# A change to a kernel

A Trainium2 kernel in raw Bass. Each change is traced through the code before it is run; then its result is given, and at the end why.

## The inputs

From the reference program:

~~~python
kernel_name = 'mk_adaln_ffn_d1_seqx_r8_2e0ff6'
~~~

The reference program's inputs, by name, type and shape:

~~~text
x: float32 [128, 32, 512]
itok_B_3_7: int32 [128]
L0_cond_A: float32 [8, 512, 16]
L0_cond_B: float32 [8, 16, 512]
L0_ffn_gate_w: int32 [1376, 512]
L0_ffn_gate_s: float32 [1376, 1]
L0_ffn_up_w: int32 [1376, 512]
L0_ffn_up_s: float32 [1376, 1]
L0_ffn_down_w: int32 [512, 1376]
L0_ffn_down_s: float32 [512, 1]
~~~

## The kernel

This version passes the check below.

~~~python
from contextlib import ExitStack
import numpy as np
import concourse.bass as bass
from concourse import mybir
F32 = mybir.dt.float32
F32R = mybir.dt.float32r
BF16 = mybir.dt.bfloat16
I32 = mybir.dt.int32
ALU = mybir.AluOpType
ACT = mybir.ActivationFunctionType
AX = mybir.AxisListType
P = 128
NB, TOK, D = 128, 32, 512
NA, R = 8, 16
F = 1376
HALVES, SLOTS = 2, 4
TERMS = 4
PER = 8
NG = NB // PER
GT = PER * TOK
TILES = GT // P
TB = P // TOK
DC = D // P
CW = 512
CHUNKS = [(c, min(CW, F - c)) for c in range(0, F, CW)]
NC = len(CHUNKS)
BLOCKS = [(f, min(P, F - f)) for f in range(0, F, P)]
SB = CW // GT
NS = -(-len(BLOCKS) // SB)
AGW = 2 * F
WARMUP = 10
UNROLL = 4
IOTA, BNUM, IDENT, ADAPTER, WHI, WLO, SELHI, SELLO = 0, 1, 2, 3, 4, 5, 6, 7
NCONST = SELLO + 1
NSEL = NCONST - WHI
def blocks_of(width):
    return [(o, min(P, width - o)) for o in range(0, width, P)]
def constants():
    k = np.zeros((P, NCONST * P), np.float32)
    def put(n, m):
        k[:, n * P:(n + 1) * P] = m
    put(IDENT, np.eye(P))
    src = np.arange(P)
    half, slot, rank = src // (SLOTS * R), src // R % SLOTS, src % R
    dst = np.arange(P)
    dhalf, term, drank = dst // (TERMS * R), dst // R % TERMS, dst % R
    same = (half[:, None] == dhalf) & (rank[:, None] == drank)
    put(WHI, same & (term % 2 == 0))
    put(WLO, same & (term % 2 == 1))
    put(SELHI, same & (slot[:, None] == 0) & (term // 2 == 0))
    put(SELLO, same & (slot[:, None] == 0) & (term // 2 == 1))
    put(IOTA, np.arange(P)[None, :])
    put(BNUM, np.arange(P)[:, None])
    put(ADAPTER, (src // R)[:, None])
    return k.astype(mybir.dt.np(BF16))
def reached(engine, sem, count):
    if not isinstance(count, int) or count > 0:
        engine.wait_ge(sem, count)
def over_groups(engine, group):
    for k in range(UNROLL):
        group(0, 0, k)
    with engine.Fori(1, NG // UNROLL - 1) as turn:
        base = engine.snap(turn * UNROLL)
        steps = engine.snap(turn * (UNROLL * NS))
        for k in range(UNROLL):
            group(base, steps, k)
    for k in range(UNROLL):
        group(NG - UNROLL, (NG - UNROLL) * NS, k)
def program(nc, x, ids, lora_a, lora_b, gate_w, gate_s, up_w, up_s, down_w, down_s, consts, out):
    with ExitStack() as ctx:
        def sb(name, shape, dt):
            return ctx.enter_context(nc.sbuf_tensor(name, shape, dt))
        def sem(name):
            return ctx.enter_context(nc.semaphore(name))
        kb = sb("consts_bf", [P, NCONST * P], BF16)
        kf = sb("consts_f32", [P, WHI * P], F32)
        kr = sb("selectors", [P, NSEL * P], F32R)
        ident_bf = kb[:, IDENT * P:(IDENT + 1) * P]
        iota = kf[:, IOTA * P:(IOTA + 1) * P]
        batch_no = kf[:, BNUM * P:(BNUM + 1) * P]
        ident = kf[:, IDENT * P:(IDENT + 1) * P]
        adapter_of_row = kf[:, ADAPTER * P:ADAPTER * P + 1]
        def selector(n):
            return kr[:, (n - WHI) * P:(n - WHI + 1) * P]
        ids_col = sb("ids_col", [P, 1], I32)
        ids_row = sb("ids_row", [P, NB], I32)
        slot_col = sb("slot_col", [P, 1], I32)
        slot_row = sb("slot_row", [P, NB], I32)
        key_col = sb("key_col", [P, 1], F32)
        key_row = sb("key_row", [P, NB], F32)
        before = sb("before", [P, NB], F32)
        place = sb("place", [P, 1], F32)
        ids_f = sb("ids_f", [P, 1], F32)
        permute = sb("permute", [P, NB], F32)
        ids_wide = sb("ids_wide", [P, P], F32)
        order = sb("order", [1, NB], I32)
        sorted_ids = sb("sorted_ids", [P, NB], I32)
        routes = sb("routes", [1, NG, 2], I32)
        slots_wide = sb("slots_wide", [P, NB], I32)
        slot_mask = sb("slot_mask", [P, SLOTS, NB], F32)
        adapter_mask = sb("adapter_mask", [P, NB], F32)
        a_f = sb("a_f", [P, NA, DC * R], F32)
        a_hi = sb("a_hi", [P, DC, P], F32R)
        a_lo = sb("a_lo", [P, DC, P], F32R)
        b_nat = sb("b_nat", [P, D], F32)
        bt = sb("bt", [P, DC, P], F32)
        down_scale = sb("down_scale", [P, D], F32)
        NBF = 5
        w_bf = sb("w_bf", [P, NBF, 4 * D], BF16)
        gt = sb("gt", [P, 2, DC, CW], F32R)
        ag_hi = sb("ag_hi", [P, AGW], F32R)
        ag_lo = sb("ag_lo", [P, AGW], F32R)
        ag_all = sb("ag_all", [P, SLOTS * AGW], F32R)
        down_t = sb("down_t", [P, len(blocks_of(F)), D], F32R)
        ag_cur = [ag_hi, ag_lo]
        x_in = sb("x_in", [P, UNROLL * TILES, D], F32)
        xt = sb("xt", [P, DC, GT], F32)
        um = sb("um", [P, GT], F32)
        u_hi = sb("u_hi", [P, GT], F32R)
        u_lo = sb("u_lo", [P, GT], F32R)
        w = sb("w", [P, 2, GT], F32R)
        w_slot = sb("w_slot", [P, 2, SLOTS, GT], F32R)
        silu = sb("silu", [P, 2, CW], F32)
        h = sb("h", [P, 2, CW], F32)
        h_hi = sb("h_hi", [P, 2, CW], F32R)
        h_lo = sb("h_lo", [P, 2, CW], F32R)
        Y_RING = 2 * TILES
        y = sb("y", [P, Y_RING, D], F32)
        ag = h
        scales = y
        bank = [ctx.enter_context(nc.psum_tensor(f"bank{n}", [P, CW], F32)) for n in range(8)]
        gate_ps, up_ps = [bank[0], bank[2]], [bank[1], bank[3]]
        y_ps = [bank[4], bank[5]]
        xt_ps, u_ps, w_ps = [bank[6], bank[7]], bank[6][:, 0:GT], bank[7][:, 0:GT]
        wt_ps = [bank[m][:, 0:CW // 2].bitcast(BF16) for m in (0, 1, 2, 4)]
        ag_ps = bank[3]
        sel_ps = [bank[5], bank[7]]
        sort_ps = bank[7]
        first_w_ps = bank[6][:, GT:2 * GT]
        warm = sb("warm", [P, CW], BF16)
        warm_ready = sem("warm_ready")
        table_in = sem("table_in")
        sort_consts_in = sem("sort_consts_in")
        consts_in, ids_in, a_in, b_in = sem("consts_in"), sem("ids_in"), sem("a_in"), sem("b_in")
        scales_in, down_scale_in = [sem(f"scales_in{n}") for n in range(2 * NC)], sem("down_scale_in")
        NW = 2 * NC + DC
        w_in = [sem(f"w_in{n}") for n in range(NW)]
        sort_step, consts_ready = sem("sort_step"), sem("consts_ready")
        permute_ready, sorted_ready, order_ready = sem("permute_ready"), sem("sorted_ready"), sem("order_ready")
        bt_ready, bt_copied = sem("bt_ready"), sem("bt_copied")
        a_split = sem("a_split")
        wt_ready, wt_copied = sem("wt_ready"), [sem("wt_copied_dve"), sem("wt_copied_act")]
        ag_ready, ag_scaled, ag_hi_ready, ag_lo_ready = sem("ag_ready"), sem("ag_scaled"), sem("ag_hi_ready"), sem("ag_lo_ready")
        sel_ready, sel_copied = sem("sel_ready"), [sem("sel_copied_dve"), sem("sel_copied_act")]
        slots_in = sem("slots_in")
        x_loaded = [sem(f"x_loaded{k}") for k in range(UNROLL * TILES)]
        ag_in = [sem("ag_in0"), sem("ag_in1")]
        xt_ready, xt_copied = sem("xt_ready"), sem("xt_copied")
        u_ready, um_ready, u_hi_ready, u_split = sem("u_ready"), sem("um_ready"), sem("u_hi_ready"), sem("u_split")
        w_ready, w_copied = sem("w_ready"), sem("w_copied")
        parts_ready = sem("parts_ready")
        gu_ready, silu_ready, h_ready = sem("gu_ready"), sem("silu_ready"), sem("h_ready")
        hi_ready, lo_ready = sem("hi_ready"), sem("lo_ready")
        down_done, y_scaled, res_ready = sem("down_done"), sem("y_scaled"), sem("res_ready")
        last_res_ready = sem("last_res_ready")
        y_stored = [sem(f"y_stored{n}") for n in range(Y_RING)]
        SLOT_DMAS = (SLOTS - 1) * HALVES * TERMS
        def ag_columns(n):
            f0, width = CHUNKS[n // 2]
            return slice(n % 2 * F + f0, n % 2 * F + f0 + width)
        def step_blocks(c):
            return [(b, c * SB + b, BLOCKS[c * SB + b][1]) for b in range(min(SB, len(BLOCKS) - c * SB))]
        def used(buffer, par, c):
            blocks = step_blocks(c)
            return buffer[0:blocks[0][2], par, 0:len(blocks) * GT]
        def used_ps(ps, c):
            blocks = step_blocks(c)
            return ps[0:blocks[0][2], 0:len(blocks) * GT]
        def w_block(n):
            if n < 2 * NC:
                return D, blocks_of(CHUNKS[n // 2][1])
            return F, [(0, P)]
        def w_parts(n):
            width, tiles = w_block(n)
            full = sum(size == P for _, size in tiles)
            parts = [(P, 0, full * width)]
            if full < len(tiles):
                parts.append((tiles[-1][1], full * width, width))
            return parts
        ROUNDS = range(-1, 2 * NC)
        IN_ROUND = {n: [n + 1] for n in range(-1, 2 * NC - 1)} | {2 * NC - 1: []}
        for n in range(DC):
            IN_ROUND[2 * NC - 3 + min(n, 2)].append(2 * NC + n)
        WT_RING = len(wt_ps)
        WT = []
        WT_ROUND, WT_END = {}, {}
        for n in ROUNDS:
            start = len(WT)
            for b in IN_ROUND[n]:
                WT += [(b, q) for q in range(DC if b < 2 * NC else NC)]
                WT_END[b] = len(WT)
            WT_ROUND[n] = range(start, min(start + WT_RING, len(WT))), range(min(start + WT_RING, len(WT)), len(WT))
        DEAL = (1, 1, 1, 1) + (0, 1, 1, 0, 1, 1, 0, 1) * 4
        SEL_DEAL = (0, 1, 0, 1, 1, 0)
        U_STEP, W_STEP = 3, 4
        FRONT = 3
        def dealt(m):
            return DEAL[m]
        def copied_by(engine_no, count):
            return sum(dealt(m) == engine_no for m in range(count))
        def sel_copied_by(engine_no, count):
            return sum(e == engine_no for e in SEL_DEAL[:count])
        block = ctx.enter_context(nc.Block())
        @block.sync
        def _(sp):
            sp.dma_start(ids_row[:, :], ids.rearrange("(o b) -> o b", o=1).to_broadcast([P, NB])).then_inc(ids_in, 16)
            sp.dma_start(ids_col[:, :], ids.rearrange("(b o) -> b o", o=1)).then_inc(ids_in, 16)
            sp.dma_start(kb[:, 0:WHI * P], consts[:, 0:WHI * P]).then_inc(sort_consts_in, 16)
            sp.dma_start(a_f[:, :, :], lora_a.rearrange("i (p c) r -> p i (c r)", c=DC)).then_inc(a_in, 16)
            sp.dma_start(kb[:, WHI * P:NCONST * P], consts[:, WHI * P:NCONST * P]).then_inc(consts_in, 16)
            def load_scales(n):
                (f0, width), src = CHUNKS[n // 2], gate_s if n % 2 == 0 else up_s
                if n >= Y_RING:
                    sp.wait_ge(ag_scaled, n - Y_RING + 1)
                sp.dma_start(scales[:, n % Y_RING, 0:width], src[f0:f0 + width, :].rearrange("f o -> o f").to_broadcast([P, width]))\
                  .then_inc(scales_in[n], 16)
            load_scales(0)
            rows_in = x.rearrange("b n d -> (b n) d")
            rows_out = out.rearrange("b n d -> (b n) d")
            held = {use: [sp.alloc_register(f"{use}{j}") for j in range(TB)] for use in ("loaded_batch", "stored_batch")}
            copied_slot = sp.alloc_register("copied_slot")
            def batches_of(tile, use):
                sp.load(held[use], order[0:1, bass.ds(tile * TB, TB)])
                return [sp.snap(r, min_val=0, max_val=NB - 1) for r in held[use]]
            def load_x(base, k, ahead):
                for t in range(TILES):
                    slot = (k + ahead) % UNROLL * TILES + t
                    tile = (base + (k + ahead)) * TILES + t
                    batches = batches_of(tile, "loaded_batch")
                    if not isinstance(tile, int) or tile >= UNROLL * TILES:
                        sp.wait_ge(res_ready, tile - (UNROLL * TILES - 1))
                    for j, b in enumerate(batches):
                        sp.dma_start(x_in[j * TOK:(j + 1) * TOK, slot, :], rows_in[bass.ds(b * TOK, TOK), :]).then_inc(x_loaded[slot], 16)
            def store_y(base, k, back, last=False):
                for t in range(TILES):
                    tile = (base + (k - back)) * TILES + t
                    slot = (k - back) % 2 * TILES + t
                    batches = batches_of(tile, "stored_batch")
                    if last:
                        sp.wait_ge(last_res_ready, t + 1)
                    else:
                        sp.wait_ge(res_ready, tile + 1)
                    for j, b in enumerate(batches):
                        sp.dma_start(rows_out[bass.ds(b * TOK, TOK), :], y[j * TOK:(j + 1) * TOK, slot, :]).then_inc(y_stored[slot], 16)
            sp.wait_ge(w_in[0], 16 * len(w_parts(0)))
            load_scales(1)
            sp.dma_start(b_nat[:, :], lora_b.rearrange("i r d -> (i r) d")).then_inc(b_in, 16)
            load_scales(2)
            sp.wait_ge(order_ready, 1)
            for k in range(UNROLL - 1):
                load_x(0, 0, k)
                if k < 2:
                    load_scales(k + 3)
            load_scales(2 * NC - 1)
            sp.dma_start(down_scale[:, :], down_s.rearrange("d o -> o d").to_broadcast([P, D])).then_inc(down_scale_in, 16)
            def copy_slot(base, steps, k):
                g, par = base + (k + 1), (k + 1) % 2
                sp.load([copied_slot], routes[0:1, bass.ds(g, 1), 0:1])
                slot = sp.snap(copied_slot, min_val=0, max_val=SLOTS - 1)
                sp.wait_ge(gu_ready, steps + k * NS)
                if isinstance(g, int) and g == 2:
                    sp.wait_ge(slots_in, 16 * SLOT_DMAS)
                    sp.wait_ge(sel_ready, 2 * NC)
                sp.dma_start(ag_cur[par][:, :].bitcast(F32), ag_all[:, bass.ds(slot * AGW, AGW)].bitcast(F32)).then_inc(ag_in[par], 16)
            def fill_slots():
                sp.wait_ge(ag_hi_ready, 2 * NC)
                sp.wait_ge(ag_lo_ready, 2 * NC)
                for s in range(1, SLOTS):
                    for half in range(HALVES):
                        src = (half * SLOTS + s) * R
                        for term in range(TERMS):
                            dst = (half * TERMS + term) * R
                            part = ag_hi if term // 2 == 0 else ag_lo
                            sp.dma_start(ag_all[dst:dst + R, s * AGW:(s + 1) * AGW].bitcast(F32),
                                         part[src:src + R, :].bitcast(F32)).then_inc(slots_in, 16)
            def group(base, steps, k):
                first = isinstance(base, int) and base + k == 0
                if not first:
                    store_y(base, k, 1)
                if not (isinstance(base, int) and base + k + UNROLL - 1 >= NG):
                    load_x(base, k, UNROLL - 1)
                if first:
                    fill_slots()
                elif not (isinstance(base, int) and base + k + 1 >= NG):
                    copy_slot(base, steps, k)
            over_groups(sp, group)
            store_y(NG - UNROLL, UNROLL - 1, 0, last=True)
            for slot in range(Y_RING):
                sp.wait_ge(y_stored[slot], 16 * TB * NG // 2)
        @block.gpsimd
        def _(pool):
            for n in range(NW):
                if n >= NBF:
                    pool.wait_ge(wt_ready, WT_END[n - NBF])
                if n < 2 * NC:
                    src = gate_w if n % 2 == 0 else up_w
                    f0 = CHUNKS[n // 2][0]
                    for rows, c0, cols in w_parts(n):
                        r0, tiles = f0 + c0 // D * P, cols // D
                        pool.dma_start(w_bf[0:rows, n % NBF, c0:c0 + cols].rearrange("p (t d) -> p t d", t=tiles),
                                       src[r0:r0 + rows * tiles, :].rearrange("(t p) d -> p t d", t=tiles)).then_inc(w_in[n], 16)
                else:
                    r0 = (n - 2 * NC) * P
                    pool.dma_start(w_bf[:, n % NBF, 0:F], down_w[r0:r0 + P, :]).then_inc(w_in[n], 16)
            def part_slots(base, k, ahead):
                g, par = base + (k + ahead), (k + ahead) % 2
                mask = slot_mask[:, :, bass.ds(g * PER, PER)].unsqueeze(3).to_broadcast([P, SLOTS, PER, TOK])
                pool.wait_ge(w_copied, g + 1)
                nc.gpsimd.tensor_tensor(w_slot[:, par, :, :].rearrange("p s (j t) -> p s j t", j=PER),
                                        w[:, par, :].rearrange("p (j t) -> p j t", j=PER).unsqueeze(1)
                                        .to_broadcast([P, SLOTS, PER, TOK]), mask, ALU.mult).then_inc(parts_ready, 1)
            def add_residual(base, k, back):
                for t in range(TILES):
                    slot, x_slot = (k - back) % 2 * TILES + t, (k - back) % UNROLL * TILES + t
                    pool.wait_ge(y_scaled, (base + (k - back)) * TILES + (t + 1))
                    nc.gpsimd.tensor_tensor(y[:, slot, :], y[:, slot, :], x_in[:, x_slot, :], ALU.add).then_inc(res_ready, 1)
            pool.wait_ge(order_ready, 2)
            part_slots(0, 0, 0)
            def group(base, steps, k):
                if not (isinstance(base, int) and base + k + 1 == NG):
                    part_slots(base, k, 1)
                if not (isinstance(base, int) and base + k == 0):
                    add_residual(base, k, 1)
            over_groups(pool, group)
        def wt_copy(engine_no, engine, copy, m):
            n, q = WT[m]
            engine.wait_ge(wt_ready, m + 1)
            src = wt_ps[m % WT_RING]
            if n < 2 * NC:
                width = CHUNKS[n // 2][1]
                if n >= 2:
                    engine.wait_ge(ag_ready, n - 1)
                copy(gt[:, n % 2, q, 0:width], src[:, 0:width]).then_inc(wt_copied[engine_no], 1)
            else:
                c = n - 2 * NC
                tiles = blocks_of(CHUNKS[q][1])
                full = sum(size == P for _, size in tiles)
                k0 = CHUNKS[q][0] // P
                last = copy(down_t[:, k0:k0 + full, c * P:(c + 1) * P],
                            src[:, 0:full * P].rearrange("p (t d) -> p t d", t=full))
                if full < len(tiles):
                    size = tiles[-1][1]
                    last = copy(down_t[0:size, k0 + full, c * P:(c + 1) * P], src[0:size, full * P:(full + 1) * P])
                last.then_inc(wt_copied[engine_no], 1)
        def sel_copy(engine_no, engine, copy, n):
            engine.wait_ge(sel_ready, n + 1)
            width = CHUNKS[n // 2][1]
            copy(ag_all[:, ag_columns(n)], sel_ps[n % 2][:, 0:width]).then_inc(sel_copied[engine_no], 1)
        def last_sel_copy(engine_no, engine, copy):
            if SEL_DEAL[2 * NC - 1] == engine_no:
                sel_copy(engine_no, engine, copy, 2 * NC - 1)
        def prepare(engine_no, engine, copy, ag_stage, ag_low, front):
            for n in ROUNDS:
                early, late = ([m for m in part if dealt(m) == engine_no] for part in WT_ROUND[n])
                for m in early:
                    wt_copy(engine_no, engine, copy, m)
                front(n)
                if engine_no == 0:
                    ag_stage(n)
                for m in late:
                    wt_copy(engine_no, engine, copy, m)
                if engine_no == 1:
                    ag_stage(n)
                if n >= 1:
                    if SEL_DEAL[n - 1] == engine_no:
                        sel_copy(engine_no, engine, copy, n - 1)
                ag_low(n)
        @block.scalar
        def _(act):
            def copy(dst, src):
                return nc.scalar.activation(dst, src, ACT.Copy)
            act.wait_ge(sort_consts_in, 16)
            nc.scalar.activation(silu[:, 0, 0:1], kb[:, IDENT * P:IDENT * P + 1], ACT.Silu).then_inc(table_in, 1)
            act.wait_ge(table_in, 1)
            def ag_stage(n):
                if 0 <= n < 2 * NC:
                    width = CHUNKS[n // 2][1]
                    act.wait_ge(ag_scaled, n + 1)
                    copy(ag_hi[:, ag_columns(n)], ag[:, n % 2, 0:width]).then_inc(ag_hi_ready, 1)
            def copy_xt(base, k, ahead, t, ps):
                g = base + (k + ahead)
                act.wait_ge(xt_ready, g * TILES + (t + 1))
                reached(act, u_ready, g)
                copy(xt[:, :, t * P:(t + 1) * P], ps[:, :].rearrange("p (c m) -> p c m", c=DC)).then_inc(xt_copied, 1)
            def copy_w(base, steps, k, ahead, ps):
                g, par = base + (k + ahead), (k + ahead) % 2
                act.wait_ge(w_ready, g + 1)
                if steps is not None:
                    reached(act, gu_ready, steps + k * NS)
                reached(act, parts_ready, g - 1)
                copy(w[:, par, :], ps).then_inc(w_copied, 1)
            def front(n):
                if n == FRONT - 1:
                    act.wait_ge(bt_ready, 1)
                    copy(bt[:, :, :].rearrange("p c m -> p (c m)"), bank[6][:, :]).then_inc(bt_copied, 1)
                elif n == FRONT:
                    copy_xt(0, 0, 0, 0, bank[6])
                elif n == FRONT + 1:
                    copy_xt(0, 0, 0, 1, bank[6])
                elif n == FRONT + 2:
                    copy_w(0, None, 0, 0, first_w_ps)
            prepare(1, act, copy, ag_stage, lambda n: None, front)
            def split_hi(s, par, c):
                act.wait_ge(h_ready, s + 1)
                reached(act, down_done, (s - 1) * TILES)
                copy(used(h_hi, par, c), used(h, par, c)).then_inc(hi_ready, 1)
            def group(base, steps, k):
                g = base + k
                final = isinstance(base, int) and g + 1 == NG
                for c in range(NS):
                    s, par = steps + (k * NS + c), (NS * k + c) % 2
                    if isinstance(s, int) and s == 0:
                        last_sel_copy(1, act, copy)
                    if c - 1 in range(TILES) and not final:
                        copy_xt(base, k, 1, c - 1, xt_ps[c - 1])
                    if c == W_STEP + 1 and not final:
                        copy_w(base, steps, k, 1, w_ps)
                    act.wait_ge(gu_ready, s + 1)
                    reached(act, h_ready, s - 1)
                    nc.scalar.activation(used(silu, par, c), used_ps(gate_ps[par], c), ACT.Silu).then_inc(silu_ready, 1)
                    if not (isinstance(s, int) and s == 0):
                        split_hi(s - 1, 1 - par, (c - 1) % NS)
            over_groups(act, group)
            split_hi(NG * NS - 1, (NG * NS - 1) % 2, NS - 1)
        @block.vector
        def _(dve):
            steps = [0]
            def then(instruction):
                steps[0] += 1
                instruction.then_inc(sort_step, 1)
                dve.wait_ge(sort_step, steps[0])
            nc.vector.memset(warm[:, :], 0.0).then_inc(warm_ready, 1)
            dve.wait_ge(ids_in, 32)
            then(nc.vector.tensor_scalar(slot_row[:, :], ids_row[:, :], SLOTS - 1, None, ALU.bitwise_and))
            then(nc.vector.tensor_scalar(slot_col[:, :], ids_col[:, :], SLOTS - 1, None, ALU.bitwise_and))
            dve.wait_ge(sort_consts_in, 16)
            then(nc.vector.tensor_copy(kf[:, :], kb[:, 0:WHI * P]))
            then(nc.vector.scalar_tensor_tensor(key_row[:, :], slot_row[:, :], float(NB), iota, ALU.mult, ALU.add))
            then(nc.vector.scalar_tensor_tensor(key_col[:, :], slot_col[:, :], float(NB), batch_no[:, 0:1], ALU.mult, ALU.add))
            then(nc.vector.tensor_copy(ids_f[:, :], ids_col[:, :]))
            then(nc.vector.tensor_scalar(before[:, :], key_row[:, :], key_col[:, 0:1], None, ALU.is_lt))
            then(nc.vector.tensor_reduce(place[:, :], before[:, :], AX.X, ALU.add))
            nc.vector.tensor_scalar(ids_wide[:, :], iota, 0.0, ids_f[:, 0:1], ALU.mult, ALU.add)
            nc.vector.tensor_scalar(permute[:, :], iota, place[:, 0:1], None, ALU.is_equal).then_inc(permute_ready, 1)
            dve.wait_ge(a_in, 16)
            a_by_chunk = a_f[:, :, :].rearrange("p i (c r) -> p c i r", c=DC)
            hi, lo = (a[:, :, :].rearrange("p c (i r) -> p c i r", i=NA) for a in (a_hi, a_lo))
            then(nc.vector.tensor_copy(hi, a_by_chunk))
            nc.vector.tensor_tensor(lo, a_by_chunk, hi, ALU.subtract).then_inc(a_split, 1)
            def take_order():
                dve.wait_ge(sorted_ready, 1)
                nc.vector.tensor_copy(order[:, :], sort_ps[0:1, 0:NB])
                nc.vector.tensor_copy(sorted_ids[:, :], sort_ps[:, NB:2 * NB]).then_inc(order_ready, 1)
                dve.wait_ge(consts_in, 16)
                nc.vector.tensor_copy(kr[:, :], kb[:, WHI * P:NCONST * P]).then_inc(consts_ready, 1)
            def routes_and_masks():
                nc.vector.tensor_scalar(adapter_mask[:, :], sorted_ids[:, :], adapter_of_row, None, ALU.is_equal)
                then(nc.vector.tensor_scalar(slots_wide[:, :], sorted_ids[:, :], SLOTS - 1, None, ALU.bitwise_and))
                by_group = slots_wide[0:1, :].rearrange("o (g j) -> o g j", j=PER)
                nc.vector.tensor_copy(routes[:, :, 0], by_group[:, :, 0])
                nc.vector.tensor_tensor(routes[:, :, 1], by_group[:, :, PER - 1], by_group[:, :, 0], ALU.subtract)
                for n in range(SLOTS):
                    last = nc.vector.tensor_scalar(slot_mask[:, n, :], slots_wide[:, :], float(n), None, ALU.is_equal)
                last.then_inc(order_ready, 1)
            def ag_stage(n):
                if 0 <= n < 2 * NC:
                    dve.wait_ge(scales_in[n], 16)
                    width = CHUNKS[n // 2][1]
                    dve.wait_ge(ag_ready, n + 1)
                    reached(dve, ag_lo_ready, n - 1)
                    nc.vector.tensor_tensor(ag[:, n % 2, 0:width], ag_ps[:, 0:width], scales[:, n % Y_RING, 0:width],
                                            ALU.mult).then_inc(ag_scaled, 1)
            def ag_low(n):
                if not 0 <= n < 2 * NC:
                    return
                par, width = n % 2, CHUNKS[n // 2][1]
                dve.wait_ge(ag_hi_ready, n + 1)
                nc.vector.tensor_tensor(ag_lo[:, ag_columns(n)], ag[:, par, 0:width], ag_hi[:, ag_columns(n)],
                                        ALU.subtract).then_inc(ag_lo_ready, 1)
            def split_u(base, k, ahead):
                g = base + (k + ahead)
                mask = adapter_mask[:, bass.ds(g * PER, PER)].unsqueeze(2).to_broadcast([P, PER, TOK])
                src = u_ps.rearrange("p (j t) -> p j t", j=PER)
                dve.wait_ge(u_ready, g + 1)
                reached(dve, u_split, g)
                nc.vector.tensor_tensor(um[:, :].rearrange("p (j t) -> p j t", j=PER), src, mask, ALU.mult).then_inc(um_ready, 1)
                reached(dve, w_ready, g)
                dve.wait_ge(um_ready, g + 1)
                nc.vector.tensor_copy(u_hi[:, :], um[:, :]).then_inc(u_hi_ready, 1)
                dve.wait_ge(u_hi_ready, g + 1)
                nc.vector.tensor_tensor(u_lo[:, :], um[:, :], u_hi[:, :], ALU.subtract).then_inc(u_split, 1)
            def front(n):
                if n == FRONT - 1:
                    dve.wait_ge(order_ready, 1)
                    routes_and_masks()
                elif n == FRONT + 1:
                    split_u(0, 0, 0)
            take_order()
            prepare(0, dve, nc.vector.tensor_copy, ag_stage, ag_low, front)
            dve.wait_ge(down_scale_in, 16)
            def split_lo(s, par, c):
                dve.wait_ge(hi_ready, s + 1)
                nc.vector.tensor_tensor(used(h_lo, par, c), used(h, par, c), used(h_hi, par, c), ALU.subtract).then_inc(lo_ready, 1)
            def scale_y(base, k, back):
                for t in range(TILES):
                    tile, slot = (base + (k - back)) * TILES + t, (k - back) % 2 * TILES + t
                    dve.wait_ge(down_done, (base + (k - back)) * (NS * TILES) + ((NS - 1) * TILES + t + 1))
                    if not isinstance(tile, int) or tile >= Y_RING:
                        dve.wait_ge(y_stored[slot], 16 * TB // Y_RING * (tile - slot))
                    nc.vector.tensor_tensor(y[:, slot, :], y_ps[t][:, :], down_scale[:, :], ALU.mult).then_inc(y_scaled, 1)
            def group(base, steps, k):
                g = base + k
                final = isinstance(base, int) and g + 1 == NG
                for c in range(NS):
                    s, par = steps + (k * NS + c), (NS * k + c) % 2
                    if isinstance(s, int) and s == 0:
                        last_sel_copy(0, dve, nc.vector.tensor_copy)
                    if c == U_STEP + 1 and not final:
                        split_u(base, k, 1)
                    if c == 2 and not (isinstance(g, int) and g == 0):
                        scale_y(base, k, 1)
                    dve.wait_ge(silu_ready, s + 1)
                    reached(dve, lo_ready, s - 1)
                    nc.vector.tensor_tensor(used(h, par, c), used(silu, par, c), used_ps(up_ps[par], c), ALU.mult).then_inc(h_ready, 1)
                    if not (isinstance(s, int) and s == 0):
                        split_lo(s - 1, 1 - par, (c - 1) % NS)
            over_groups(dve, group)
            split_lo(NG * NS - 1, (NG * NS - 1) % 2, NS - 1)
            scale_y(NG - UNROLL, UNROLL - 1, 0)
            for t in range(TILES):
                slot, x_slot = (NG - 1) % 2 * TILES + t, (NG - 1) % UNROLL * TILES + t
                dve.wait_ge(y_scaled, (NG - 1) * TILES + t + 1)
                nc.vector.tensor_tensor(y[:, slot, :], y[:, slot, :], x_in[:, x_slot, :], ALU.add).then_inc(last_res_ready, 1)
        @block.tensor
        def _(pe):
            def sort_products():
                pe.wait_ge(permute_ready, 1)
                nc.tensor.matmul(sort_ps[:, 0:NB], batch_no, permute[:, :], start=True, stop=True)
                nc.tensor.matmul(sort_ps[:, NB:2 * NB], ids_wide[:, :], permute[:, :], start=True, stop=True)\
                  .then_inc(sorted_ready, 1)
            def wt_transposes(m):
                n, q = WT[m]
                if q == 0:
                    pe.wait_ge(w_in[n], 16 * len(w_parts(n)))
                if m >= WT_RING:
                    before = m - WT_RING
                    pe.wait_ge(wt_copied[dealt(before)], copied_by(dealt(before), before + 1))
                dst = wt_ps[m % WT_RING]
                if n < 2 * NC:
                    for t, (o, size) in enumerate(blocks_of(CHUNKS[n // 2][1])):
                        rows = w_bf[0:size, n % NBF, t * D:(t + 1) * D].rearrange("f (p c) -> f c p", c=DC)
                        last = nc.tensor.transpose(dst[:, o:o + size], rows[:, q, :], ident_bf[0:size, 0:size])
                else:
                    for t, (o, size) in enumerate(blocks_of(CHUNKS[q][1])):
                        at = CHUNKS[q][0] + o
                        last = nc.tensor.transpose(dst[0:size, t * P:(t + 1) * P], w_bf[:, n % NBF, at:at + size],
                                                   ident_bf)
                last.then_inc(wt_ready, 1)
            def ag_products(n):
                if n == 0:
                    pe.wait_ge(a_split, 1)
                width = CHUNKS[n // 2][1]
                reached(pe, ag_scaled, n)
                for e in range(2):
                    pe.wait_ge(wt_copied[e], copied_by(e, WT_END[n]))
                for q in range(DC):
                    for part in (a_lo, a_hi):
                        last = nc.tensor.matmul(ag_ps[:, 0:width], part[:, q, :], gt[:, n % 2, q, 0:width],
                                                start=(q == 0 and part is a_lo), stop=(q == DC - 1 and part is a_hi))
                last.then_inc(ag_ready, 1)
            def spread(n):
                width = CHUNKS[n // 2][1]
                if n == 0:
                    pe.wait_ge(consts_ready, 1)
                pe.wait_ge(ag_lo_ready, n + 1)
                if n == 0:
                    pe.wait_ge(order_ready, 1)
                if n >= 2:
                    pe.wait_ge(sel_copied[SEL_DEAL[n - 2]], sel_copied_by(SEL_DEAL[n - 2], n - 1))
                dst = sel_ps[n % 2][:, 0:width]
                nc.tensor.matmul(dst, selector(SELHI), ag_hi[:, ag_columns(n)], start=True, stop=False)
                nc.tensor.matmul(dst, selector(SELLO), ag_lo[:, ag_columns(n)], start=False, stop=True).then_inc(sel_ready, 1)
            def transpose_x(base, k, ahead, t, ps):
                slot = (k + ahead) % UNROLL * TILES + t
                pe.wait_ge(x_loaded[slot], 16 * TB // UNROLL * (base + (k + ahead) - (k + ahead) % UNROLL) + 16 * TB)
                for c in range(DC):
                    last = nc.tensor.transpose(ps[:, c * P:(c + 1) * P], x_in[:, slot, c * P:(c + 1) * P], ident)
                last.then_inc(xt_ready, 1)
            def down_ranks(g):
                pe.wait_ge(xt_copied, g * TILES + TILES)
                for c in range(DC):
                    last = nc.tensor.matmul(u_ps, bt[:, c, :], xt[:, c, :], start=(c == 0), stop=(c == DC - 1))
                last.then_inc(u_ready, 1)
            def spread_u(g, ps):
                pe.wait_ge(u_split, g + 1)
                nc.tensor.matmul(ps, selector(WHI), u_hi[:, :], start=True, stop=False)
                nc.tensor.matmul(ps, selector(WLO), u_lo[:, :], start=False, stop=True).then_inc(w_ready, 1)
            routes_held = [[pe.alloc_register(f"route{par}{n}") for n in range(2)] for par in range(2)]
            def load_route(g, par):
                pe.load(routes_held[par], routes[0:1, bass.ds(g, 1), :])
            def front(n):
                if n == FRONT - 1:
                    pe.wait_ge(b_in, 16)
                    for c in range(DC):
                        last = nc.tensor.transpose(bank[6][:, c * P:(c + 1) * P], b_nat[:, c * P:(c + 1) * P], ident)
                    last.then_inc(bt_ready, 1)
                elif n == FRONT:
                    pe.wait_ge(bt_copied, 1)
                    transpose_x(0, 0, 0, 0, bank[6])
                elif n == FRONT + 1:
                    down_ranks(0)
                elif n == FRONT + 2:
                    spread_u(0, first_w_ps)
                    load_route(0, 0)
            pe.wait_ge(warm_ready, 1)
            for _ in range(WARMUP):
                nc.tensor.matmul(ag_ps[:, :], warm[:, 0:P], warm[:, :], start=True, stop=True)
            pe.wait_ge(sort_consts_in, 16)
            for n in ROUNDS:
                for m in WT_ROUND[n][0]:
                    wt_transposes(m)
                front(n)
                if n == -1:
                    sort_products()
                if 0 <= n < 2 * NC:
                    ag_products(n)
                for m in WT_ROUND[n][1]:
                    wt_transposes(m)
                if n == FRONT:
                    pe.wait_ge(xt_copied, 1)
                    transpose_x(0, 0, 0, 1, bank[6])
                if n >= 1:
                    spread(n - 1)
            def spread_in_place(c):
                for e in range(2):
                    pe.wait_ge(sel_copied[e], sel_copied_by(e, 2 * (c * SB * P // CW + 1)))
                    pe.wait_ge(wt_copied[e], copied_by(e, len(WT) - 2 if c == 0 else len(WT)))
                if c == 1:
                    for e in range(2):
                        pe.wait_ge(sel_copied[e], sel_copied_by(e, 2 * NC))
            def gate_up(base, steps, k, c, route):
                g, s, par = base + k, steps + (k * NS + c), (NS * k + c) % 2
                first_slot, meets = route
                def products(terms):
                    for b, n, size in step_blocks(c):
                        for kind, dst in ((0, gate_ps[par]), (1, up_ps[par])):
                            for m, (ag, at, rhs) in enumerate(terms):
                                col = at + kind * F + BLOCKS[n][0]
                                last = nc.tensor.matmul(dst[0:size, b * GT:(b + 1) * GT], ag[:, col:col + size], rhs,
                                                        start=(m == 0), stop=(m == len(terms) - 1))
                    last.then_inc(gu_ready, 1)
                def passes(slots):
                    reached(pe, h_ready, s - 1)
                    if c == 0:
                        pe.wait_ge(parts_ready, g + 1)
                    products([(ag_all, n * AGW, w_slot[:, k % 2, n, :]) for n in slots])
                def one_slot(ag):
                    reached(pe, h_ready, s - 1)
                    if c == 0:
                        pe.wait_ge(w_copied, g + 1)
                        if ag is not ag_all:
                            pe.wait_ge(ag_in[k % 2], 8 * (base + (k - k % 2)))
                    products([(ag, 0, w[:, k % 2, :])])
                if isinstance(g, int) and g < 2:
                    with pe.If(first_slot + meets == 0):
                        one_slot(ag_all)
                    with pe.Else():
                        if s == 0:
                            pe.wait_ge(slots_in, 16 * SLOT_DMAS)
                        passes(range(SLOTS))
                    return
                with pe.If(meets == 0):
                    one_slot(ag_cur[k % 2])
                with pe.Else():
                    with pe.If(meets == 1):
                        with pe.If(first_slot == 0):
                            passes((0, 1))
                        with pe.Else():
                            with pe.If(first_slot == 1):
                                passes((1, 2))
                            with pe.Else():
                                passes((2, 3))
                    with pe.Else():
                        passes(range(SLOTS))
            def down(g, s, par, c):
                pe.wait_ge(lo_ready, s + 1)
                blocks = step_blocks(c)
                for t in range(TILES):
                    if c == 0:
                        reached(pe, y_scaled, (g - 1) * TILES + (t + 1))
                    for b, n, size in blocks:
                        for part in (h_lo, h_hi):
                            last = nc.tensor.matmul(y_ps[t][:, :], part[0:size, par, b * GT + t * P:b * GT + (t + 1) * P],
                                                    down_t[0:size, n, :], start=(n == 0 and part is h_lo),
                                                    stop=(n == len(BLOCKS) - 1 and part is h_hi))
                    last.then_inc(down_done, 1)
            def group(base, steps, k):
                g = base + k
                final = isinstance(base, int) and g + 1 == NG
                first = isinstance(base, int) and g == 0
                route = [pe.snap(r, min_val=0, max_val=SLOTS - 1) for r in routes_held[k % 2]]
                for c in range(NS):
                    s, par = steps + (k * NS + c), (NS * k + c) % 2
                    if first:
                        spread_in_place(c)
                    gate_up(base, steps, k, c, route)
                    if not final:
                        if c in range(TILES):
                            transpose_x(base, k, 1, c, xt_ps[c])
                        if c == 1:
                            load_route(g + 1, (k + 1) % 2)
                        if c == U_STEP:
                            down_ranks(g + 1)
                        if c == W_STEP + 0:
                            spread_u(g + 1, w_ps)
                    if first and c == 0:
                        spread(2 * NC - 1)
                    if not (first and c < 2):
                        down(g if c >= 2 else g - 1, s - 2, par, (c - 2) % NS)
            over_groups(pe, group)
            S = NG * NS
            down(NG - 1, S - 2, S % 2, NS - 2)
            down(NG - 1, S - 1, (S - 1) % 2, NS - 1)
def kernel(x, itok_B_3_7, L0_cond_A, L0_cond_B, L0_ffn_gate_w, L0_ffn_gate_s, L0_ffn_up_w, L0_ffn_up_s,
           L0_ffn_down_w, L0_ffn_down_s):
    import concourse.bacc as bacc
    from concourse.bass_utils import run_bass_kernel_spmd
    arrays = {"x_in_dram": x, "ids_dram": itok_B_3_7, "lora_a_dram": L0_cond_A, "lora_b_dram": L0_cond_B,
              "gate_w_dram": L0_ffn_gate_w, "gate_s_dram": L0_ffn_gate_s, "up_w_dram": L0_ffn_up_w,
              "up_s_dram": L0_ffn_up_s, "down_w_dram": L0_ffn_down_w, "down_s_dram": L0_ffn_down_s,
              "consts_dram": constants()}
    arrays = {name: np.ascontiguousarray(a) for name, a in arrays.items()}
    nc = bacc.Bacc("TRN2", target_bir_lowering=False, num_devices=1)
    aps = [nc.dram_tensor(name, a.shape, mybir.dt.from_np(a.dtype), kind="ExternalInput").ap() for name, a in arrays.items()]
    out = nc.dram_tensor("out_dram", (NB, TOK, D), F32, kind="ExternalOutput").ap()
    program(nc, *aps, out)
    r = run_bass_kernel_spmd(nc, [arrays], core_ids=[0])
    return r.results[0]["out_dram"]
~~~

## The check

Each version is built for the chip and then run in the instruction-level simulator with its race detector on. The run must end, and the outputs must be finite and agree with the reference within bounds. A version can fail by a data race, a semaphore race, a deadlock, NaN or inf, wrong values, a read of memory that it has not written, or a refusal by the build. The simulator fills memory that was never written with NaN and refuses most reads of bytes that still belong to an earlier tile.

## Change 1, to the kernel above

~~~diff
--- before.py
+++ after.py
@@ -285,14 +285,14 @@
                                          part[src:src + R, :].bitcast(F32)).then_inc(slots_in, 16)
             def group(base, steps, k):
                 first = isinstance(base, int) and base + k == 0
+                if not first and not (isinstance(base, int) and base + k + 1 >= NG):
+                    copy_slot(base, steps, k)
                 if not first:
                     store_y(base, k, 1)
                 if not (isinstance(base, int) and base + k + UNROLL - 1 >= NG):
                     load_x(base, k, UNROLL - 1)
                 if first:
                     fill_slots()
-                elif not (isinstance(base, int) and base + k + 1 >= NG):
-                    copy_slot(base, steps, k)
             over_groups(sp, group)
             store_y(NG - UNROLL, UNROLL - 1, 0, last=True)
             for slot in range(Y_RING):
~~~

### Trace

1. The diff has two hunks, both in the `group` function of `@block.sync`.
 - Added at the top: `copy_slot(base, steps, k)` for every group except the first and the last. It touches `routes`, `copied_slot`, `gu_ready`, `slots_in`, `sel_ready`, `ag_all`, `ag_cur[par]` and `ag_in[par]`.
 - Removed at the bottom: the `elif` calling the same function under the same condition. `fill_slots()` stays for group 0. No shape or count changes.

2. Constants: F=1376 gives 11 blocks; GT=256, SB=2, NS=6, NC=3, NG=16, TB=4, TILES=2. Copies are still issued for g=2..15, with `ag_in[0]` and `ag_in[1]` alternating. The PE wait `8 * (base + (k - k % 2))` gives 16 for g=2 and 3, 32 for g=4 and 5, and 112 for g=14 and 15. This matches one, two and seven copies per parity.

3. What did the old position supply? `store_y` waits `res_ready >= tile + 1`, and at trip 1 the copy came behind that wait. It is now reached without it, so every fact borrowed from it must come from elsewhere.

4. Is `routes` written before `sp.load([copied_slot], routes[...])`? The load stands before the `gu_ready` wait, and SP earlier waits only `order_ready` 1, while `routes` is written afterwards in `routes_and_masks`. Before trip 1, SP runs trip 0, whose `fill_slots` waits `ag_lo_ready` 6. DVE issues `routes_and_masks` in `front(2)`, and `ag_low(2)` through `ag_low(5)` later. The Trainium skill's PSUM page states that the VectorE queue is strict FIFO, and its VectorE page has a not-held next op start only after the earlier op's flush. The sixth increment also follows several semaphore round trips: `ag_low(5)` needs `ag_hi_ready` 6, which needs `ag_scaled` 6 issued by DVE after the routes. The load therefore reads written values.

5. Is slot 0 of `ag_all` complete at the first copy (g=2)? The copy waits `gu_ready >= 6`. PE's `spread_in_place(1)` waits for all six `sel_copied` increments before step 1, and `gu_ready` reaches 6 only after step 5. Slots 1..3 come from the DMAs counted by `slots_in` at 16*24=384, waited explicitly on SP. Both sources are closed without `res_ready`.

6. Can the copy overwrite `ag_hi` or `ag_lo` while they are read? `ag_hi` is overwritten at g=2: the slot DMAs have landed, PE's `spread` reads are done by `sel_ready` 6, and DVE's reads by `ag_lo_ready` 6. `ag_lo` goes at g=3, after the same SP waits. At a middle trip, g0=7, the copy for group 8 writes `ag_cur[0]`, last read by group 6. The wait is `gu_ready >= 42`, which is all steps of groups 0..6. PE matmuls complete in program order, so those reads are over. Group 7 reads the other parity.

7. Can `ag_in[0]` be met by the wrong copy? Group 8's wait for 64 stands before its step 0. The copy for group 10 is issued at trip 9 behind `gu_ready >= 54`, after all of group 8, so it cannot contribute to that wait. A group that crosses a slot takes no `ag_in` wait; does the move bring its copy nearer the next of the same parity? Both copies move earlier by about the same part of a group, and they remain two groups apart. Neither `store_y` nor `load_x` waited on a copy's completion, so no completion edge is lost.

8. Deadlock: SP at trip g0 now holds back the stores of g0-1 and the loads of g0+3 until `gu_ready` is 6*g0. Does PE need either to finish group g0-1? It transposes x of g0, loaded at trip g0-3 or in the preamble. DVE's `scale_y` there handles g0-2 and needs the stores of g0-4, issued at trip g0-3. For g0=7: x of 7 was loaded at trip 4, and the stores of 3 were issued at trip 4. Pool's residual for g0-2 has only the `y_scaled` wait of its own. No cycle forms.

9. First trip: PE group 0 may wait `slots_in`, whose DMAs are issued at trip 0, and needs x of group 1 from the preamble. `sel_ready` 6 comes from `spread(5)` in group 0, step 0. Last trips: the copy for group 15 is issued at trip 14 behind `gu_ready >= 84`; trip 15 has no copy, and the final stores are unchanged.

10. Registers: `copied_slot` is loaded and snapped directly before its DMA, separate from `held`. The `store_y` and `load_x` waits travel with their DMAs, so reuse of `x_in` and `y` stays guarded.

11. Forecast: the riskiest new access is the earlier `routes` load at trip 1, closed by `sp.wait_ge(ag_lo_ready, 2 * NC)`. The early overwrite is closed by `gu_ready`. The change should only start the copy sooner.

Verdict before the run: it passes the check (chance of passing: 93 in 100).

### Result

The version failed with a data race.

~~~text
RaceCondition: Single-core race (core 0)
WRITE(ag_lo) without proper synchronization with prior op WRITE(ag_lo) that updates ag_in1 to 16, but this WRITE only waited on ag_in1 >= 0. Both are SDMA packets (numbered per (queue, engine) ring, over the whole run, in the order their producers registered them): prior is packets on HWDGE queue of SP (qSPDynamicHW) engines 0,1,2,3,4,5,6,7,8,9,10,11,12,13,14,15 (#86 on engine 0); current is packets on HWDGE queue of SP (qSPDynamicHW) engines 0,1,2,3,4,5,6,7,8,9,10,11,12,13,14,15 (#120 on engine 0): same ring (engine 0), but no packet from #86 up to (not including) #120 carries DMB or WB, and  [cut]
Prior Instruction I-566 :  SP DMACopy out=[dt.float32@ag_lo_set:[[2752, 128], [1, 2752]]] in=[dt.float32@ag_all_set:R[SP_tmp_564][[11008, 128], [1, 2752]]] queue=qSPDynamicHW mode=Copy oob_is_err=True cce_op=AluOpType.bypass single_packet=False ant_dge_precooked=False  update:S[ag_in1]+=16
Current Instruction I-909 :  SP DMACopy out=[dt.float32@ag_lo_set:[[2752, 128], [1, 2752]]] in=[dt.float32@ag_all_set:R[SP_tmp_907][[11008, 128], [1, 2752]]] queue=qSPDynamicHW mode=Copy oob_is_err=True cce_op=AluOpType.bypass single_packet=False ant_dge_precooked=False  update:S[ag_in1]+=16
~~~

## Trying a fix

The message names two copies into `ag_lo`. The prior raises `ag_in1` to 16, so it is the first odd copy, group 3's. The current is likely group 5's, issued at trip 4. Only `one_slot` waits on `ag_in`, so a group 3 that meets several slots never awaits its copy; that the input does this is inferred. Before the change, `store_y` at trip 4 waited for `res_ready` 8. That follows group 3's last `down`, which PE issues after group 4's step 0 and its `ag_in[0]` wait, and copy 4's increments follow copy 3's writes on the rings. Moving `copy_slot` up leaves `gu_ready` 24, which precedes that wait. SP must await the previous same-parity copy itself: 8 * (base + (k - 1 - par)), giving 0, 0, 16, 16 for groups 2 to 5 and 96 for 15. A wait in `copy_slot` covers both parities and every route; moving the call back would undo the change.

~~~diff
--- before.py
+++ after.py
@@ -269,4 +269,5 @@
                 slot = sp.snap(copied_slot, min_val=0, max_val=SLOTS - 1)
                 sp.wait_ge(gu_ready, steps + k * NS)
+                reached(sp, ag_in[par], 8 * (base + (k - 1 - par)))
                 if isinstance(g, int) and g == 2:
                     sp.wait_ge(slots_in, 16 * SLOT_DMAS)
~~~

Each copy now starts only after all earlier copies into its buffer have landed, also where a group crossed slots, while `gu_ready` still guards the reads. The counts name only copies already issued by SP, so no deadlock arises, and each new increment follows those that earlier waits counted. The risks are the register expression with a negative offset, whose value stays positive in the loop, and a later race that the first one hid. Both look small. Chance of passing: 91 in 100.

The patched version passed the check.

The run confirms that awaiting the previous same-parity copy closes the race; it does not show which groups cross slots, and nothing was run on a chip. The patch cures the fault. The try's "its `ag_in[0]` wait" holds only where group 4 takes `one_slot`. The early copy stays, but a late copy can now hold back SP's later stores and loads. A wait on PE in `passes` at `c == 0` is another place.

## Why change 1 failed

The deciding rule is from the Trainium skill's DMA page: one ring does not order a write after an earlier write, while the full semaphore count shows that the data has landed. Where group 3 crossed a slot, only a route through PE's wait for group 4's copy protected these lines before the change, and only when group 4 met one slot; where group 3 met one slot, PE waited for its copy itself. Late writes could leave old rows in `ag_lo`; with groups of work between the copies, actual harm on a chip is unclear.

The trace in hindsight. Step 7 asked about exactly this case, "A group that crosses a slot takes no `ag_in` wait", then closed it with "they remain two groups apart". Distance is not a wait. Its sentence "Neither `store_y` nor `load_x` waited on a copy's completion, so no completion edge is lost" holds only for direct waits, and `res_ready` carried an indirect one.

Step 6 checked the overwrite against the buffer's readers only (PE, DVE and the slot DMAs), never against the previous DMA's write into the same buffer. Setting `passes`, which waits `parts_ready` and nothing on `ag_in`, beside the `gu_ready` wait of the next copy would have shown the gap before the run. Step 3 promised to recover each fact borrowed from `res_ready`, but this one was not listed. Step 11's "closed by `gu_ready`" covers the readers alone; the patched version adds the missing wait on the writer.

Two slips did not affect the outcome. Step 1 counts two hunks where the diff has one. Step 4 reverses the VectorE page, which has a held instruction wait for the earlier ones and a not-held one start earlier; the `routes` load rests instead on SP's `ag_lo_ready` wait, whose increments are attached to later VectorE instructions.

To carry over. When a DMA into a reused buffer is moved ahead of a wait, trace the previous DMA's completion semaphore, or that of a later DMA whose increments follow its writes on the same rings (same queue and engines), to the new issue point along every branch of the consumer, including a branch that never reads the buffer; also follow what the passed wait implied through other engines.
